# A change to a kernel

A Trainium2 kernel in Tile for eight cores. Each change is traced through the code before it is run; then its result is given, and at the end why.

## The inputs

From the reference program:

~~~python
kernel_name = 'mk_cond_resid_d4_seqx_r8_66fecd'
~~~

The reference program's inputs, by name, type and shape, before any split over the cores:

~~~text
x: bfloat16 [64, 32, 256]
cond_2048: bfloat16 [64, 256]
L0_cond_ada_w: bfloat16 [256, 1536]
L0_cond_ada_b: bfloat16 [1536]
L0_cond_qkv_w: bfloat16 [256, 6144]
L0_cond_qkv_b: bfloat16 [6144]
L0_cond_out_w: bfloat16 [2048, 256]
L0_cond_out_b: bfloat16 [256]
L0_cond_ffn_w1: bfloat16 [256, 1024]
L0_cond_ffn_b1: bfloat16 [1024]
L0_cond_ffn_w2: bfloat16 [1024, 256]
L0_cond_ffn_b2: bfloat16 [256]
L1_cond_W_ih: bfloat16 [256, 768]
L1_cond_W_hh: bfloat16 [256, 768]
L1_cond_b_ih: bfloat16 [768]
L1_cond_b_hh: bfloat16 [768]
L2_cond_rms_weight: bfloat16 [256]
L2_cond_Wk: bfloat16 [256, 256]
L2_cond_Wo: bfloat16 [256, 256]
L2_cond_ln_gamma: bfloat16 [256]
L2_cond_ln_beta: bfloat16 [256]
L3_cond_coupling: bfloat16 [256, 256]
L3_cond_bias: bfloat16 [256]
~~~

## The kernel

This version passes the check below. Parts that the changes do not touch are left out, as marked.

~~~python
import math
import concourse.bass as bass
import concourse.tile as tile
from concourse import mybir
from concourse.masks import make_identity
F32 = mybir.dt.float32
BF16 = mybir.dt.bfloat16
ACT = mybir.ActivationFunctionType
ALU = mybir.AluOpType
AX = mybir.AxisListType
PE, DVE, ACTE, POOL = (mybir.EngineType.PE, mybir.EngineType.DVE, mybir.EngineType.Activation, mybir.EngineType.Pool)
DT = 0.01
A1 = 0.5 * DT
EPS_FHN = 0.08
ALPHA = 0.7
BETA = 0.8
# ... lines 17 to 286 stand in the diff
            nc.vector.memset(nz[:], 0.0)
            hb = lw.tile([128, 32], BF16, name="hb")
            hf = lw.tile([128, 32], F32, name="hf")
            nc.vector.tensor_copy(hb[:, 1::2].rearrange("p (c b) -> p c b", c=2), cown)
            nc.vector.tensor_copy(hf[:, 1::2].rearrange("p (c b) -> p c b", c=2), cown)
            for t in range(32):
                th, tl = t // 16, t % 16
                hk = [hb[:, 16 * k + 1:16 * k + 16:2] for k in range(2)]
                for c in range(2):
                    for k in range(2):
                        mm(pr_[:, t, c, :], whh[:, k, c * 128:c * 128 + 128], hk[k], False, k == 1)
                for c in range(2):
                    for k in range(2):
                        mm(ph_[th][:, tl, c, :, 0], whh[:, k, 512 + c * 128:512 + c * 128 + 128], hk[k], False, k == 1)
                for c in range(2):
                    for k in range(2):
                        mm(pz_[:, t, c, :], whh[:, k, 256 + c * 128:256 + c * 128 + 128], hk[k], False, k == 1)
                nc.scalar.activation(rz[:, 1::2], pr_[:, t].rearrange("p c b -> p (c b)"), ACT.Sigmoid)
                zz = lw.tile([128, 16, 2], F32, name="zz")
                zt = lw.tile([128, 16], F32, name="zt")
                pzt = pz_[:, t].rearrange("p c b -> p (c b)")
                nc.scalar.activation(zt[:], pzt, ACT.Sigmoid)
                nc.scalar.activation(zz[:, :, 0], pzt, ACT.Sigmoid, scale=-1.0)
                so = ps_[t % 2][:, :32]
                nc.vector.tensor_tensor_scan(so, rz[:], ph_[th][:, tl].rearrange("p c b w -> p (c b w)"), 0.0, ALU.mult, ALU.add)
                nc.vector.tensor_tensor(zz[:, :, 1], zt[:], hf[:, 1::2], ALU.mult)
                nc.scalar.activation(nz[:, 1::2], so[:, 1::2], ACT.Tanh)
                hb = lw.tile([128, 32], BF16, name="hb")
                hf = lw.tile([128, 32], F32, name="hf")
                zzf = zz[:].rearrange("p n w -> p (n w)")
                nc.vector.tensor_tensor_scan(hb[:], nz[:], zzf, 0.0, ALU.mult, ALU.add)
                nc.vector.tensor_tensor_scan(hf[:], nz[:], zzf, 0.0, ALU.mult, ALU.add)
                nc.gpsimd.tensor_tensor(x2s[:, :, :, t], x1s[:, :, :, t], hf[:, 1::2].rearrange("p (c b) -> p c b", c=2), ALU.add)
        x3s = cp.tile([128, 2, 8, 32], F32, name="x3s")
        E = cp.tile([128, 2, 8, 32], F32, name="E")
        with tc.psum_pool(name="ps2", bufs=4) as pp, tc.sbuf_pool(name="l2", bufs=1) as lp:
            def bank(n=512):
                return pp.tile([128, n], F32, name="bank", tag="bank")
            qrow = lp.tile([128, 2], F32, name="qrow")
            nc.vector.tensor_tensor(qrow[:], V[:, R_C1:R_C1 + 2], V[:, R_RMS:R_RMS + 2], ALU.mult)
            qbc = lp.tile([128, 2, 128], BF16, name="qbc")
            nc.vector.tensor_copy(qbc[:], qrow[:].unsqueeze(2).broadcast_to([128, 2, 128]))
            blk = lp.tile([128, 2, 64], F32, name="blk")
            blkb = lp.tile([128, 2, 64], BF16, name="blkb")
            nc.vector.tensor_reduce(blk[:], x2s[:].rearrange("p c b (n f) -> p c (b n) f", f=4), AX.X, ALU.add)
            nc.vector.tensor_copy(blkb[:], blk[:])
            pk = bank()
            for m in range(2):
                for k in range(2):
                    mm(pk[:, m * 64:(m + 1) * 64], wT[:, 0, k, m * 128:(m + 1) * 128], blkb[:, k, :], k == 0, k == 1)
# ... lines 337 to 340 left out
            nc.scalar.activation(k2[:], pkv, ACT.Square)
            psc = bank()
            for m in range(2):
                mm(psc[:, :64], qbc[:, m, :], kb[:, m, :], m == 0, m == 1)
            pms = bank()
            for m in range(2):
                mm(pms[:, :64], ones[:], k2[:, m, :], m == 0, m == 1)
            lr = lp.tile([128, 64], F32, name="lr")
            rr = lp.tile([128, 64], F32, name="rr")
            nc.scalar.activation(lr[:], pms[:, :64], ACT.Ln, bias=eps6[:], scale=1.0 / 256)
            nc.scalar.activation(rr[:], lr[:], ACT.Exp, scale=-0.5)
            scs = lp.tile([128, 8, 8], F32, name="scs")
            nc.vector.tensor_tensor(scs[:].rearrange("p b n -> p (b n)"), psc[:, :64], rr[:], ALU.mult)
            mx = lp.tile([128, 8], F32, name="mx2")
            nc.vector.tensor_reduce(mx[:], scs[:], AX.X, ALU.max)
            nc.vector.tensor_tensor(scs[:], scs[:], mx[:].unsqueeze(2).broadcast_to([128, 8, 8]), ALU.subtract)
            ex = lp.tile([128, 8, 8], F32, name="ex2")
            nc.scalar.activation(ex[:], scs[:], ACT.Exp)
            sm = lp.tile([128, 8], F32, name="sm2")
            nc.vector.tensor_reduce(sm[:], ex[:], AX.X, ALU.add)
            rs = lp.tile([128, 8], F32, name="rs2")
            nc.vector.reciprocal(rs[:], sm[:])
            at = lp.tile([128, 2, 8], F32, name="at")
            for c in range(2):
                wb = lp.tile([128, 8, 8], F32, name=f"wb{c}")
                nc.vector.tensor_tensor(wb[:], ex[:], blk[:, c, :].rearrange("p (b n) -> p b n", n=8), ALU.mult)
                nc.vector.tensor_reduce(at[:, c, :], wb[:], AX.X, ALU.add)
            atb = lp.tile([128, 2, 8], BF16, name="atb")
            nc.vector.tensor_tensor(atb[:], at[:], rs[:].unsqueeze(1).broadcast_to([128, 2, 8]), ALU.mult)
            pj = bank()
            for m in range(2):
                for k in range(2):
                    mm(pj[:, m * 8:(m + 1) * 8], wT[:, 1, k, m * 128:(m + 1) * 128], atb[:, k, :], k == 0, k == 1)
            y = lp.tile([128, 2, 256], F32, name="y2")
            yb = lp.tile([128, 2, 256], BF16, name="yb")
            for m in range(2):
                nc.vector.tensor_tensor(y[:, m].rearrange("p (b t) -> p b t", t=32), x2s[:, m], pj[:, m * 8:(m + 1) * 8].unsqueeze(2).broadcast_to([128, 8, 32]), ALU.add)
                nc.scalar.copy(yb[:, m], y[:, m])
            pm = bank()
            for m in range(2):
                mm(pm[:, :256], ones[:], yb[:, m, :], m == 0, m == 1)
            mub = lp.tile([128, 256], F32, name="mub2")
            nc.scalar.mul(mub[:], pm[:, :256], 1.0 / 256)
            yc = lp.tile([128, 2, 256], F32, name="yc")
            sq = lp.tile([128, 2, 256], BF16, name="sq2")
            for m in range(2):
                nc.vector.tensor_tensor(yc[:, m, :], y[:, m, :], mub[:], ALU.subtract)
                nc.scalar.activation(sq[:, m, :], yc[:, m, :], ACT.Square)
            pvv = bank()
            for m in range(2):
                mm(pvv[:, :256], ones[:], sq[:, m, :], m == 0, m == 1)
            l2 = lp.tile([128, 256], F32, name="l2")
            r2 = lp.tile([128, 256], F32, name="r2")
            nc.scalar.activation(l2[:], pvv[:, :256], ACT.Ln, bias=eps6[:], scale=1.0 / 256)
            nc.scalar.activation(r2[:], l2[:], ACT.Exp, scale=-0.5)
            eb = lp.tile([128, 2], F32, name="eb")
            nc.vector.tensor_scalar(eb[:], V[:, R_L3B:R_L3B + 2], -SHIFT, None, ALU.add)
            for m in range(2):
                t1 = lp.tile([128, 256], F32, name=f"t1_{m}")
                nc.vector.tensor_tensor(t1[:], yc[:, m, :], r2[:], ALU.mult)
                t2 = lp.tile([128, 256], F32, name=f"t2_{m}")
                nc.vector.tensor_scalar(t2[:], t1[:], V[:, R_GAM + m:R_GAM + m + 1], V[:, R_BET + m:R_BET + m + 1], ALU.mult, ALU.add)
                nc.vector.tensor_tensor(x3s[:, m].rearrange("p b t -> p (b t)"), t2[:], x2s[:, m].rearrange("p b t -> p (b t)"), ALU.add)
                nc.vector.tensor_scalar(E[:, m], x3s[:, m], eb[:, m:m + 1], None, ALU.add)
        def scaled(name, src, v, shape):
            t_ = cp.tile(shape, BF16, name=name)
            nc.gpsimd.tensor_scalar(t_[:], src, v, None, ALU.mult)
            return t_
        wC = wT[:, 2]
        wC2 = scaled("wC2", wT[:, 2], 2.0, [128, 2, 256])
        wC3 = wT3
        wC6 = scaled("wC6", wT3[:], 2.0, [128, 2, 256])
        n3ident = scaled("n3ident", ident[:], -3.0, [128, 128])
        n15ident = scaled("n15ident", ident[:], -1.5, [128, 128])
        def quad(name, c1, c3):
            q = cp.tile([128, 16, 4], F32, name=name)
# ... lines 417 to 421 left out
        qd1 = quad("qd1", A1 / 81.0, -A1 / 3.0)
        qd2 = quad("qd2", 2 * A1 / 81.0, -2 * A1 / 3.0)
        WMAX = A1 * (CLAMP ** 3 / 3.0 - CLAMP)
        KB = KAPPA * BETA
        with tc.psum_pool(name="ps3", bufs=1) as pp, \
                tc.sbuf_pool(name="l3", bufs=1) as lp, tc.sbuf_pool(name="l3w", bufs=3) as lw:
            TB = [pp.tile([128, 512], F32, name=f"TB{i}") for i in range(3)]
            SB = [pp.tile([128, 512], F32, name=f"SB{i}") for i in range(3)]
            pt = pp.tile([128, 1024], BF16, name="pt")
# ... lines 431 to 437 left out
            for dst, k, eng in ((AE3b, 3.0, nc.vector), (AE6, 6.0, nc.vector)):
                eng.tensor_scalar(dst[:].rearrange("p t (c b) -> p t c b", c=2), ev, k * A1, None, ALU.mult)
            def new(name, dt=F32, bufs=None):
                return lw.tile([128, 16], dt, name=name, bufs=bufs) if bufs else lw.tile([128, 16], dt, name=name)
            def d3(ap):
                return ap.unsqueeze(2).broadcast_to([128, ap.shape[1], 3])
            def inj(i, w, src, start=False, which="ts"):
                if "t" in which:
                    mm(tb[i], w[:], src, start, True)
                if "s" in which:
                    mm(sb[i][:, :, 1:4], w[:], d3(src), start, True)
            def couple(i, w, T, which):
                for m in range(2):
                    for k in range(2):
                        l = w[:, k, m * 128:(m + 1) * 128]
                        r = T[:, k * 8:k * 8 + 8]
                        if which == "t":
                            mm(tb[i][:, m * 8:m * 8 + 8], l, r, False, True)
                        else:
                            mm(sb[i][:, m * 8:m * 8 + 8, 1:4], l, d3(r), False, True)
            def tanh(src):
                T = new("T", BF16, 6)
                nc.scalar.activation(T[:], src, ACT.Tanh, scale=third)
                return T
            def scan(src, q):
                w = lw.tile([128, 16, 4], BF16, name="w", bufs=6)
                nc.vector.tensor_tensor_scan(w[:].rearrange("p n w -> p (n w)"), q[:].rearrange("p n w -> p (n w)"), src.rearrange("p n w -> p (n w)"), 0.0, ALU.add, ALU.mult)
                return w
            def clip(name, src, lo, hi, dt=F32):
                o = new(name, dt)
                nc.vector.tensor_scalar(o[:], src, lo, hi, ALU.max, ALU.min)
                return o
            def stt(name, in0, s, in1, dt=F32):
                o = new(name, dt)
                nc.vector.scalar_tensor_tensor(o[:], in0, s, in1, ALU.mult, ALU.add)
# ... lines 473 to 477 left out
            def amul(name, src, v, dt=F32):
                o = new(name, dt)
                nc.scalar.mul(o[:], src, v)
# ... lines 481 to 483 left out
            def emit_out(t, qf):
                nonlocal OT
                if t % 16 == 0:
                    OT = lw.tile([128, 2, 8, 16], BF16, name="OT", bufs=2)
                nc.gpsimd.tensor_tensor(OT[:, :, :, t % 16], c16(qf[:]), x3s[:, :, :, t], ALU.add)
            def send(t):
                for c in range(2):
                    nc.tensor.transpose(pt[:, c * 128:(c + 1) * 128], OT[:, c].rearrange("p b t -> p (b t)"), ident[:])
                mine = lw.tile([128, 256], BF16, name="mine", bufs=2)
                every = lw.tile([128, 8, 256], BF16, name="every", bufs=2)
                nc.vector.tensor_copy(mine[:], pt[:, :256])
# ... lines 495 to 502 left out
            N = 2
            P_LO, P_HI = 6 * A1 * (-CLAMP - SHIFT), 6 * A1 * (CLAMP - SHIFT)
            with tc.manual_schedule(engines={PE, DVE, ACTE}):
# ... lines 506 to 516 left out
                for t in range(32):
                    last = t == 31
                    T1 = tanh(tb[N])
                    w1 = scan(sb[N], qd1)
# ... lines 521 to 537 left out
                    m2 = ptt("m2", u6l[:], s2[:], ALU.subtract)
# ... lines 539 to 547 left out
                    w2 = scan(sb[0], qd1)
# ... lines 549 to 589 left out
~~~

## The check

Each version is built for the chip and then run in the instruction-level simulator with its race detector on. The run must end, and the outputs must be finite and agree with the reference within bounds. A version can fail by a data race, a semaphore race, a deadlock, NaN or inf, wrong values, a read of memory that it has not written, or a refusal by the build. The simulator fills memory that was never written with NaN and refuses most reads of bytes that still belong to an earlier tile. Tile gives a tile its slot at its first write; tiles of one tag take their slots in the order in which the code first writes them, while other ready work may be reordered; a deadlock over slots is found when the kernel is built.

## Change 1, to the kernel above

~~~diff
--- before.py
+++ after.py
@@ -17,270 +17,349 @@
 CLAMP = 20.0
 SHIFT = ALPHA / BETA
 KAPPA = 0.5 * DT * EPS_FHN
-R_ADA, R_QKV, R_OUT, R_F1, R_F2, R_RMS, R_GAM, R_BET, R_L3B, R_C1, R_OWN, R_END = 0, 12, 60, 62, 70, 72, 74, 76, 78, 80, 82, 98
+A_ADA, A_QKV, A_OWN, A_END = 0, 12, 60, 76
+R_OUT, R_F2, R_RMS, R_GAM, R_BET, R_L3B, R_C1, R_END = 0, 2, 4, 6, 8, 10, 12, 14
 def input_shard_spec():
     return {"x": (("core_a", "core_b", "hbm"), None, None)}
 def kernel(tc, ins, outs):
     nc = tc.nc
     out = outs[0]
-    pid = nc.sync.partition_id()
+    pid = nc.scalar.partition_id()
     with tc.sbuf_pool(name="const", bufs=1) as cp, tc.sbuf_pool(name="work", bufs=2) as wp:
-        vrows = cp.tile([128, 128], BF16, name="vrows")
+        ident = cp.tile([128, 128], BF16, name="ident")
+        make_identity(nc, ident[:])
+        rowsA = cp.tile([A_END, 128], BF16, name="rowsA")
+        rowsB = cp.tile([R_END, 128], BF16, name="rowsB")
         x_tok = cp.tile([128, 2, 256], BF16, name="x_tok")
         nc.sync.dma_start(out=x_tok[:], in_=ins["x"][:, :, :].rearrange("(g b) t d -> (b t) g d", g=2))
-        def vload(eng, row, n, src):
-            eng.dma_start(out=vrows[row:row + n, :], in_=src)
-        nc.sync.dma_start(out=vrows[R_OWN:R_OWN + 16, :], in_=ins["cond_2048"][bass.ds(pid * 8, 8), :].rearrange("b (c p) -> (b c) p", p=128))
-        ada_w = cp.tile([128, 2, 1536], BF16, name="ada_w")
-        nc.scalar.dma_start(out=ada_w[:], in_=ins["L0_cond_ada_w"][:, :].rearrange("(k p) m -> p k m", p=128))
-        vload(nc.gpsimd, R_ADA, 12, ins["L0_cond_ada_b"][:].rearrange("(r p) -> r p", p=128))
-        vload(nc.gpsimd, R_QKV, 48, ins["L0_cond_qkv_b"][:].rearrange("(r p) -> r p", p=128))
-        for row, n, key in ((R_OUT, 2, "L0_cond_out_b"), (R_F1, 8, "L0_cond_ffn_b1"), (R_F2, 2, "L0_cond_ffn_b2"),
-                            (R_RMS, 2, "L2_cond_rms_weight"), (R_GAM, 2, "L2_cond_ln_gamma"), (R_BET, 2, "L2_cond_ln_beta"),
-                            (R_L3B, 2, "L3_cond_bias")):
-            vload(nc.gpsimd, row, n, ins[key][:].rearrange("(r p) -> r p", p=128))
-        vload(nc.gpsimd, R_C1, 2, ins["cond_2048"][1, :].rearrange("(r p) -> r p", p=128))
-        qkv_w = cp.tile([128, 2, 6144], BF16, name="qkv_w")
-        qsrc = ins["L0_cond_qkv_w"][:, :].rearrange("(k p) m -> p k m", p=128)
-        for i in range(6):
-            e = nc.sync if i % 2 == 0 else nc.scalar
-            e.dma_start(out=qkv_w[:, :, i * 1024:(i + 1) * 1024], in_=qsrc[:, :, i * 1024:(i + 1) * 1024])
+        nc.scalar.dma_start(out=rowsA[A_OWN:A_OWN + 16, :], in_=ins["cond_2048"][bass.ds(pid * 8, 8), :].rearrange("b (c p) -> (b c) p", p=128))
+        nc.sync.dma_start(out=rowsA[A_ADA:A_ADA + 12, :], in_=ins["L0_cond_ada_b"][:].rearrange("(r p) -> r p", p=128))
+        nc.sync.dma_start(out=rowsA[A_QKV:A_QKV + 48, :], in_=ins["L0_cond_qkv_b"][:].rearrange("(r p) -> r p", p=128))
+        asrc = ins["L0_cond_ada_w"][:, :].rearrange("(k p) m -> p k m", p=128)
+        ada_w1 = cp.tile([128, 2, 512], BF16, name="ada_w1")
+        nc.sync.dma_start(out=ada_w1[:], in_=asrc[:, :, 0:512])
+        qkv_w = [cp.tile([128, 2, 3, 512], BF16, name=f"qkv_w{i}") for i in range(4)]
+        qsrc = ins["L0_cond_qkv_w"][:, :].rearrange("(k p) (w m) -> p k w m", p=128, w=3)
+        wnat = cp.tile([128, 3, 2, 256], BF16, name="wnat")
         out_w = cp.tile([128, 16, 256], BF16, name="out_w")
-        nc.sync.dma_start(out=out_w[:], in_=ins["L0_cond_out_w"][:, :].rearrange("(h p) m -> p h m", p=128))
+        for i in range(4):
+            for w in (1, 0, 2):
+                nc.sync.dma_start(out=qkv_w[i][:, :, w, :], in_=qsrc[:, :, w, i * 512:(i + 1) * 512])
+            if i == 1:
+                for j, key in enumerate(("L2_cond_Wk", "L2_cond_Wo", "L3_cond_coupling")):
+                    nc.sync.dma_start(out=wnat[:, j], in_=ins[key][:, :].rearrange("(k p) m -> p k m", p=128))
+            if i == 2:
+                nc.sync.dma_start(out=out_w[:], in_=ins["L0_cond_out_w"][:, :].rearrange("(h p) m -> p h m", p=128))
+        ada_w2 = cp.tile([128, 2, 1024], BF16, name="ada_w2")
+        nc.sync.dma_start(out=ada_w2[:], in_=asrc[:, :, 512:1536])
         w1 = cp.tile([128, 2, 1024], BF16, name="w1")
-        nc.scalar.dma_start(out=w1[:], in_=ins["L0_cond_ffn_w1"][:, :].rearrange("(k p) m -> p k m", p=128))
+        nc.sync.dma_start(out=w1[:], in_=ins["L0_cond_ffn_w1"][:, :].rearrange("(k p) m -> p k m", p=128))
         w2 = cp.tile([128, 8, 256], BF16, name="w2")
         nc.sync.dma_start(out=w2[:], in_=ins["L0_cond_ffn_w2"][:, :].rearrange("(k p) m -> p k m", p=128))
         wih = cp.tile([128, 2, 768], BF16, name="wih")
-        nc.scalar.dma_start(out=wih[:], in_=ins["L1_cond_W_ih"][:, :].rearrange("(k p) m -> p k m", p=128))
+        nc.sync.dma_start(out=wih[:], in_=ins["L1_cond_W_ih"][:, :].rearrange("(k p) m -> p k m", p=128))
         whh = cp.tile([128, 2, 768], BF16, name="whh")
         nc.sync.dma_start(out=whh[:], in_=ins["L1_cond_W_hh"][:, :].rearrange("(k p) m -> p k m", p=128))
+        for row, key in ((R_OUT, "L0_cond_out_b"), (R_F2, "L0_cond_ffn_b2"), (R_RMS, "L2_cond_rms_weight"),
+                         (R_GAM, "L2_cond_ln_gamma"), (R_BET, "L2_cond_ln_beta"), (R_L3B, "L3_cond_bias")):
+            nc.gpsimd.dma_start(out=rowsB[row:row + 2, :], in_=ins[key][:].rearrange("(r p) -> r p", p=128))
+        nc.gpsimd.dma_start(out=rowsB[R_C1:R_C1 + 2, :], in_=ins["cond_2048"][1, :].rearrange("(r p) -> r p", p=128))
+        b1row = cp.tile([1, 1024], BF16, name="b1row")
+        nc.gpsimd.dma_start(out=b1row[:], in_=ins["L0_cond_ffn_b1"][:].unsqueeze(0))
         brow = cp.tile([1, 2, 768], BF16, name="brow")
         nc.gpsimd.dma_start(out=brow[:, 0, :], in_=ins["L1_cond_b_ih"][:].unsqueeze(0))
         nc.gpsimd.dma_start(out=brow[:, 1, :], in_=ins["L1_cond_b_hh"][:].unsqueeze(0))
-        wnat = cp.tile([128, 3, 2, 256], BF16, name="wnat")
-        for i, key in enumerate(("L2_cond_Wk", "L2_cond_Wo", "L3_cond_coupling")):
-            nc.scalar.dma_start(out=wnat[:, i], in_=ins[key][:, :].rearrange("(k p) m -> p k m", p=128))
-        ident = cp.tile([128, 128], BF16, name="ident")
-        make_identity(nc, ident[:])
-        nident = cp.tile([128, 128], BF16, name="nident")
-        nc.gpsimd.tensor_scalar(nident[:], ident[:], -1.0, None, ALU.mult)
-        nident2 = cp.tile([128, 128], BF16, name="nident2")
-        nc.gpsimd.tensor_scalar(nident2[:], ident[:], -2.0, None, ALU.mult)
         ones = cp.tile([128, 128], BF16, name="ones")
         nc.vector.memset(ones[:], 1.0)
+        eps6 = cp.tile([128, 1], F32, name="eps6")
+        nc.vector.memset(eps6[:], 1e-6)
         ones1 = cp.tile([1, 256], BF16, name="ones1")
         nc.vector.memset(ones1[:], 1.0)
-        eps6 = cp.tile([128, 1], F32, name="eps6")
-        nc.vector.memset(eps6[:], 1e-6)
-        V = cp.tile([128, 98], F32, name="V")
-        xT = cp.tile([128, 2, 256], F32, name="xT")
+        junk = cp.tile([128, 4], F32, name="junk")
+        VA = cp.tile([128, A_END], F32, name="VA")
+        V = cp.tile([128, R_END], F32, name="V")
         wT = cp.tile([128, 3, 2, 256], BF16, name="wT")
         wT3 = cp.tile([128, 2, 256], BF16, name="wT3")
+        ada1 = cp.tile([128, 4, 8], F32, name="ada1")
+        ada2 = cp.tile([128, 8, 8], F32, name="ada2")
+        x1s = cp.tile([128, 2, 8, 32], F32, name="x1s")
+        x1b = cp.tile([128, 2, 256], BF16, name="x1b")
+        x2s = cp.tile([128, 2, 8, 32], F32, name="x2s")
+        cown = VA[:, A_OWN:A_OWN + 16].rearrange("p (b c) -> p c b", c=2)
         def mm(o, l, r, start, stop):
             nc.tensor.matmul(o, l, r, start=start, stop=stop, skip_group_check=True)
-        with tc.psum_pool(name="ps0", bufs=8) as pp, tc.sbuf_pool(name="l0", bufs=1) as lp:
+        with tc.psum_pool(name="ps0", bufs=5) as pp, tc.psum_pool(name="ps0b", bufs=1) as pb, tc.sbuf_pool(name="l0", bufs=1) as lp:
             def bank(dt=F32, n=512):
                 return pp.tile([128, n], dt, name="bank", tag="bank")
-            pv = bank(BF16, 1024)
-            nc.tensor.transpose(pv[:, :98], vrows[:98, :], ident[:98, :98])
-            nc.vector.tensor_copy(V[:], pv[:, :98])
-            condT = lp.tile([128, 2, 8], BF16, name="condT")
-            nc.vector.tensor_copy(condT[:].rearrange("p c b -> p b c"), pv[:, R_OWN:R_OWN + 16].rearrange("p (b c) -> p b c", c=2))
+            py = pb.tile([128, 2, 256], F32, name="py")
+            for i in range(9):
+                mm(py[:].rearrange("p m n -> p (m n)")[:, :128], ones[:], ones[:], True, True)
             xn = lp.tile([128, 2, 256], BF16, name="xn")
             mv = lp.tile([128, 2, 2], F32, name="mv")
             for g in range(2):
                 st = wp.tile([128, 6], F32, name="st")
                 nc.vector.bn_stats(st[:], x_tok[:, g, :])
                 nc.vector.bn_aggr(mv[:, g, :], st[:])
-            lnv = lp.tile([128, 2], F32, name="lnv")
+            sd = lp.tile([128, 2], F32, name="sd")
             rstd = lp.tile([128, 2], F32, name="rstd")
-            nc.scalar.activation(lnv[:], mv[:, :, 1], ACT.Ln, bias=eps6[:], scale=1.0)
-            nc.scalar.activation(rstd[:], lnv[:], ACT.Exp, scale=-0.5)
+            nc.scalar.activation(sd[:], mv[:, :, 1], ACT.Sqrt, bias=eps6[:], scale=1.0)
+            nc.scalar.activation(junk[:, 0:2], sd[:], ACT.Exp, scale=-1.0)
+            nc.vector.reciprocal(rstd[:], sd[:])
             for g in range(2):
                 nc.vector.tensor_scalar(xn[:, g, :], x_tok[:, g, :], mv[:, g, 0:1], rstd[:, g:g + 1], ALU.subtract, ALU.mult)
-            pa = bank()
-            pav = pa[:, :96].rearrange("p (m b) -> p m b", b=8)
-            for m in range(12):
-                for k in range(2):
-                    mm(pav[:, m, :], ada_w[:, k, m * 128:(m + 1) * 128], condT[:, k, :], k == 0, k == 1)
-            ada = cp.tile([128, 12, 8], F32, name="ada")
-            nc.vector.tensor_tensor(ada[:], pav, V[:, R_ADA:R_ADA + 12].unsqueeze(2).broadcast_to([128, 12, 8]), ALU.add)
-            for s in (2, 8):
-                nc.vector.tensor_scalar(ada[:, s:s + 2, :], ada[:, s:s + 2, :], 1.0, None, ALU.add)
-            def bct(ap):
-                return ap.unsqueeze(2).broadcast_to([128, 8, 32])
+            pv = bank(BF16, 1024)
+            nc.tensor.transpose(pv[:, :A_END], rowsA[:], ident[:A_END, :A_END])
+            condT = lp.tile([128, 2, 8], BF16, name="condT")
+            nc.vector.tensor_copy(condT[:].rearrange("p c b -> p b c"), pv[:, A_OWN:A_OWN + 16].rearrange("p (b c) -> p b c", c=2))
+            nc.vector.tensor_copy(VA[:], pv[:, :A_END])
+            bvb = lp.tile([128, 16], BF16, name="bvb")
+            nc.vector.tensor_copy(bvb[:], pv[:, A_QKV + 32:A_QKV + 48])
+            def ada_mm(w, n):
+                pa = bank()
+                pav = pa[:, :n * 8].rearrange("p (m b) -> p m b", b=8)
+                for m in range(n):
+                    for k in range(2):
+                        mm(pav[:, m, :], w[:, k, m * 128:(m + 1) * 128], condT[:, k, :], k == 0, k == 1)
+                return pav
+            def bc8(ap, n):
+                return ap.unsqueeze(2).broadcast_to([128, n, 8])
+            pav = ada_mm(ada_w1, 4)
+            nc.vector.tensor_tensor(ada1[:, 0:2], pav[:, 0:2], bc8(VA[:, 0:2], 2), ALU.add)
+            nc.vector.scalar_tensor_tensor(ada1[:, 2:4], pav[:, 2:4], 1.0, bc8(VA[:, 2:4], 2), ALU.add, ALU.add)
             pxn = bank(BF16, 1024)
-            px = bank(BF16, 1024)
             for c in range(2):
                 for g in range(2):
                     o = c * 256 + g * 128
                     nc.tensor.transpose(pxn[:, o:o + 128], xn[:, g, c * 128:(c + 1) * 128], ident[:])
-                    nc.tensor.transpose(px[:, o:o + 128], x_tok[:, g, c * 128:(c + 1) * 128], ident[:])
-            nc.scalar.copy(xT[:].rearrange("p c k -> p (c k)"), px[:, :512])
             x1T = lp.tile([128, 2, 256], BF16, name="x1T")
-            for c in range(2):
-                tmp = wp.tile([128, 8, 32], F32, name="tmpa")
-                nc.vector.tensor_tensor(tmp[:], pxn[:, c * 256:(c + 1) * 256].rearrange("p (b t) -> p b t", t=32), bct(ada[:, 2 + c, :]), ALU.mult)
-                nc.vector.tensor_tensor(x1T[:, c, :].rearrange("p (b t) -> p b t", t=32), tmp[:], bct(ada[:, c, :]), ALU.add)
-            for i in range(3):
-                pw = bank(BF16, 1024)
-                for c in range(2):
-                    for k in range(2):
-                        nc.tensor.transpose(pw[:, c * 256 + k * 128:c * 256 + (k + 1) * 128], wnat[:, i, k, c * 128:(c + 1) * 128], ident[:])
-                if i < 2:
-                    nc.scalar.copy(wT[:, i].rearrange("p c m -> p (c m)"), pw[:, :512])
-                else:
-                    nc.scalar.mul(wT[:, i].rearrange("p c m -> p (c m)"), pw[:, :512], A1)
-                    nc.scalar.mul(wT3[:].rearrange("p c m -> p (c m)"), pw[:, :512], 3 * A1)
-            qT = lp.tile([128, 16, 256], BF16, name="qT")
-            kT = lp.tile([128, 16, 256], BF16, name="kT")
-            vv = lp.tile([128, 2, 2048], BF16, name="vv")
-            cnt = 0
-            for base, dst in ((0, qT), (2048, kT)):
-                for h2 in range(8):
-                    pq = bank()
-                    for j in range(2):
-                        h = h2 * 2 + j
-                        for k in range(2):
-                            mm(pq[:, j * 256:(j + 1) * 256], qkv_w[:, k, base + h * 128:base + (h + 1) * 128], x1T[:, k, :], k == 0, k == 1)
-                    r = R_QKV + (base // 128) + h2 * 2
-                    if cnt % 2 == 0:
-                        nc.vector.tensor_tensor(dst[:, h2 * 2:h2 * 2 + 2, :], pq[:].rearrange("p (j n) -> p j n", j=2),
-                                                V[:, r:r + 2].unsqueeze(2).broadcast_to([128, 2, 256]), ALU.add)
-                    else:
+            tmp0 = lp.tile([128, 8, 32], F32, name="tmp0")
+            nc.vector.tensor_tensor(tmp0[:], pxn[:, 0:256].rearrange("p (b t) -> p b t", t=32), ada1[:, 2, :].unsqueeze(2).broadcast_to([128, 8, 32]), ALU.mult)
+            nc.vector.tensor_tensor(x1T[:, 0, :].rearrange("p (b t) -> p b t", t=32), tmp0[:], ada1[:, 0, :].unsqueeze(2).broadcast_to([128, 8, 32]), ALU.add)
+            tmp1 = lp.tile([128, 256], BF16, name="tmp1")
+            nc.scalar.copy(tmp1[:], pxn[:, 256:512])
+            tmp2 = lp.tile([128, 8, 32], F32, name="tmp2")
+            nc.vector.tensor_tensor(tmp2[:], tmp1[:].rearrange("p (b t) -> p b t", t=32), ada1[:, 3, :].unsqueeze(2).broadcast_to([128, 8, 32]), ALU.mult)
+            nc.vector.tensor_tensor(x1T[:, 1, :].rearrange("p (b t) -> p b t", t=32), tmp2[:], ada1[:, 1, :].unsqueeze(2).broadcast_to([128, 8, 32]), ALU.add)
+            attnT = lp.tile([128, 16, 256], BF16, name="attnT")
+            xT = lp.tile([128, 2, 256], F32, name="xT")
+            sc = 128 ** -0.5
+            def project(hg):
+                W = qkv_w[hg]
+                kT = wp.tile([128, 4, 256], BF16, name="kT")
+                qT = wp.tile([128, 4, 256], BF16, name="qT")
+                vv = wp.tile([128, 2, 512], BF16, name="vv")
+                for w, dst in ((1, kT), (0, qT)):
+                    for h2 in range(2):
+                        pq = bank()
                         for j in range(2):
-                            nc.scalar.activation(dst[:, h2 * 2 + j, :], pq[:, j * 256:(j + 1) * 256], ACT.Identity, bias=V[:, r + j:r + j + 1], scale=1.0)
-                    cnt += 1
-            for n in range(4):
+                            h = h2 * 2 + j
+                            for k in range(2):
+                                mm(pq[:, j * 256:(j + 1) * 256], W[:, k, w, h * 128:(h + 1) * 128], x1T[:, k, :], k == 0, k == 1)
+                        o = dst[:, h2 * 2:h2 * 2 + 2, :]
+                        if w == 1:
+                            nc.scalar.copy(o.rearrange("p j n -> p (j n)"), pq[:])
+                        else:
+                            r = A_QKV + hg * 4 + h2 * 2
+                            nc.vector.tensor_tensor(o, pq[:].rearrange("p (j n) -> p j n", j=2), VA[:, r:r + 2].unsqueeze(2).broadcast_to([128, 2, 256]), ALU.add)
+                return kT, qT, vv
+            def project_v(hg, vv):
                 for g in range(2):
                     pq = bank()
                     for k in range(2):
-                        mm(pq[:], x1T[:, k, g * 128:(g + 1) * 128], qkv_w[:, k, 4096 + n * 512:4096 + (n + 1) * 512], k == 0, k == 1)
-                    if g == 0:
-                        nc.vector.tensor_copy(vv[:, g, n * 512:(n + 1) * 512], pq[:])
+                        mm(pq[:], x1T[:, k, g * 128:(g + 1) * 128], qkv_w[hg][:, k, 2, :], k == 0, k == 1)
+                    nc.scalar.copy(vv[:, g, :], pq[:])
+            def scores(hg, kT, qT):
+                ps = bank()
+                psv = ps[:, :256].rearrange("p (n t) -> p n t", t=32)
+                for g in range(2):
+                    for h in range(4):
+                        for j in range(4):
+                            tk = g * 128 + j * 32
+                            mm(psv[32 * j:32 * j + 32, g * 4 + h, :], qT[:, h, tk:tk + 32], kT[:, h, tk:tk + 32], True, True)
+                mx = wp.tile([128, 8], F32, name="mx")
+                nc.vector.tensor_reduce(mx[:], psv, AX.X, ALU.max)
+                sh = wp.tile([128, 8, 32], F32, name="sh")
+                nc.vector.tensor_tensor(sh[:], psv, mx[:].unsqueeze(2).broadcast_to([128, 8, 32]), ALU.subtract)
+                ex = wp.tile([128, 8, 32], F32, name="ex")
+                nc.scalar.activation(ex[:], sh[:], ACT.Exp, scale=sc)
+                sm = wp.tile([128, 8], F32, name="sm")
+                nc.vector.tensor_reduce(sm[:], ex[:], AX.X, ALU.add)
+                rs = wp.tile([128, 8], F32, name="rs")
+                nc.vector.reciprocal(rs[:], sm[:])
+                pr = wp.tile([128, 8, 32], BF16, name="pr")
+                nc.vector.tensor_tensor(pr[:], ex[:], rs[:].unsqueeze(2).broadcast_to([128, 8, 32]), ALU.mult)
+                pT = wp.tile([128, 256], BF16, name="pT")
+                nc.vector.transpose(pT[:], pr[:].rearrange("p n t -> p (n t)"))
+                return pT, ex
+            def values(hg, vv, pT):
+                po = [pb.tile([128, 512], F32, name=f"po{i}", tag=f"po{i}") for i in range(2)]
+                for j in range(4):
+                    for g in range(2):
+                        for h in range(4):
+                            n = g * 4 + h
+                            o = (j // 2) * 256 + n * 32
+                            mm(po[j % 2][:, o:o + 32], vv[32 * j:32 * j + 32, g, h * 128:(h + 1) * 128], pT[32 * j:32 * j + 32, n * 32:n * 32 + 32], True, True)
+                for j in range(4):
+                    src = po[j % 2][:, (j // 2) * 256:(j // 2) * 256 + 256].rearrange("p (g h t) -> p g h t", g=2, h=4)
+                    dst = attnT[:, hg * 4:hg * 4 + 4, :].rearrange("p h (g j t) -> p g j h t", g=2, j=4)[:, :, j]
+                    if j % 2 == 0:
+                        nc.vector.tensor_copy(dst, src)
                     else:
-                        nc.scalar.copy(vv[:, g, n * 512:(n + 1) * 512], pq[:])
-            attnT = lp.tile([128, 16, 256], BF16, name="attnT")
-            sc = 128 ** -0.5
+                        nc.scalar.copy(dst, src)
+            def project_out(hg, first, last):
+                for g in range(2):
+                    for m in range(2):
+                        for h in range(4 * hg, 4 * hg + 4):
+                            mm(py[:, m, g * 128:(g + 1) * 128], out_w[:, h, m * 128:(m + 1) * 128], attnT[:, h, g * 128:(g + 1) * 128],
+                               first and h == 4 * hg and g == 0 and m == 0, last and h == 15)
+            st_ = {}
+            for hg in range(4):
+                kT, qT, vv = project(hg)
+                pT, ex = scores(hg, kT, qT)
+                project_v(hg, vv)
+                st_[hg] = (vv, pT)
+                if hg > 0:
+                    values(hg - 1, *st_[hg - 1])
+                if hg == 1:
+                    px = bank(BF16, 1024)
+                    for c in range(2):
+                        for g in range(2):
+                            o = c * 256 + g * 128
+                            nc.tensor.transpose(px[:, o:o + 128], x_tok[:, g, c * 128:(c + 1) * 128], ident[:])
+                    nc.scalar.copy(xT[:].rearrange("p c k -> p (c k)"), px[:, :512])
+                if hg == 2:
+                    for i in range(3):
+                        pw = bank(BF16, 1024)
+                        for c in range(2):
+                            for k in range(2):
+                                nc.tensor.transpose(pw[:, c * 256 + k * 128:c * 256 + (k + 1) * 128], wnat[:, i, k, c * 128:(c + 1) * 128], ident[:])
+                        if i < 2:
+                            nc.scalar.copy(wT[:, i].rearrange("p c m -> p (c m)"), pw[:, :512])
+                        else:
+                            nc.scalar.mul(wT[:, i].rearrange("p c m -> p (c m)"), pw[:, :512], A1)
+                            nc.scalar.mul(wT3[:].rearrange("p c m -> p (c m)"), pw[:, :512], 3 * A1)
+                if hg == 3:
+                    pvb = bank(BF16, 1024)
+                    nc.tensor.transpose(pvb[:, :R_END], rowsB[:], ident[:R_END, :R_END])
+                    nc.vector.tensor_copy(V[:], pvb[:, :R_END])
+                    pav2 = ada_mm(ada_w2, 8)
+                    nc.vector.tensor_tensor(ada2[:], pav2, bc8(VA[:, 4:12], 8), ALU.add)
+                    nc.vector.tensor_scalar(ada2[:, 4:6], ada2[:, 4:6], 1.0, None, ALU.add)
+                    pbv = bank()
+                    for m in range(2):
+                        for h in range(16):
+                            mm(pbv[:, m:m + 1], out_w[:, h, m * 128:(m + 1) * 128], bvb[:, h:h + 1], h == 0, h == 15)
+                    ob = lp.tile([128, 2], F32, name="ob")
+                    nc.vector.tensor_tensor(ob[:], pbv[:, 0:2], V[:, R_OUT:R_OUT + 2], ALU.add)
+                    og = lp.tile([128, 2, 8], F32, name="og")
+                    nc.vector.tensor_tensor(og[:], ada2[:, 0:2], bc8(ob[:], 2), ALU.mult)
+                    og2 = lp.tile([128, 2, 8], F32, name="og2")
+                    nc.vector.tensor_tensor(og2[:], ada2[:, 6:8], bc8(V[:, R_F2:R_F2 + 2], 2), ALU.mult)
+                    xg = lp.tile([128, 2, 8, 32], F32, name="xg")
+                    xg2 = lp.tile([128, 2, 8, 32], F32, name="xg2")
+                    b4 = lambda ap: ap.unsqueeze(3).broadcast_to([128, 2, 8, 32])
+                    x4 = xT[:].rearrange("p c (b t) -> p c b t", t=32)
+                    nc.gpsimd.tensor_tensor(xg[:], x4, b4(og[:]), ALU.add)
+                    nc.gpsimd.tensor_tensor(xg2[:], x4, b4(og2[:]), ALU.add)
+                    nc.gpsimd.tensor_tensor(xg2[:], xg2[:], xg[:], ALU.add)
+                    for i in range(3):
+                        project_out(i, i == 0, False)
+            values(3, *st_[3])
+            nc.scalar.activation(junk[:, 2:4], ex[:, 0, 0:2], ACT.Sqrt)
+            project_out(3, False, True)
+            moff = lp.tile([128, 128], BF16, name="moff")
+            nc.gpsimd.memset(moff[:], -1.0 / 256)
+            mdiag = lp.tile([128, 128], BF16, name="mdiag")
+            nc.gpsimd.tensor_tensor(mdiag[:], ident[:], moff[:], ALU.add)
+            def half(ap, g):
+                return ap.rearrange("p c (b t) -> p c b t", t=32)[:, :, 4 * g:4 * g + 4]
+            def bh(ap, g):
+                return ap[:, :, 4 * g:4 * g + 4].unsqueeze(3).broadcast_to([128, 2, 4, 32])
+            def flat(t_):
+                return t_[:].rearrange("p c b t -> p c (b t)")
+            hh = [{}, {}]
             for g in range(2):
-                ps = bank()
-                psv = ps[:].rearrange("p (h t) -> p h t", t=32)
-                for h in range(16):
+                d = hh[g]
+                t1 = lp.tile([128, 2, 4, 32], F32, name=f"t1_{g}")
+                nc.vector.tensor_tensor(t1[:], half(py[:], g), bh(ada2[:, 0:2], g), ALU.mult)
+                xrb = lp.tile([128, 2, 4, 32], BF16, name=f"xrb{g}")
+                nc.vector.tensor_tensor(xrb[:], t1[:], xg[:, :, 4 * g:4 * g + 4], ALU.add)
+                xx = lp.tile([128, 2, 4, 32], F32, name=f"xx{g}")
+                nc.gpsimd.tensor_tensor(xx[:], t1[:], xg2[:, :, 4 * g:4 * g + 4], ALU.add)
+                pc = bank()
+                pcv = pc[:, :256].rearrange("p (c n) -> p c n", c=2)
+                for m in range(2):
+                    mm(pcv[:, m], mdiag[:], flat(xrb)[:, m], True, False)
+                    mm(pcv[:, m], moff[:], flat(xrb)[:, 1 - m], False, True)
+                sq = lp.tile([128, 2, 128], BF16, name=f"sq{g}")
+                nc.scalar.activation(sq[:], pcv, ACT.Square)
+                pq = bank()
+                for m in range(2):
+                    mm(pq[:, :128], ones[:], sq[:, m], m == 0, m == 1)
+                xs = lp.tile([128, 2, 4, 32], F32, name=f"xs{g}")
+                nc.vector.tensor_tensor(xs[:], pc[:, :256].rearrange("p (c b t) -> p c b t", c=2, b=4), bh(ada2[:, 4:6], g), ALU.mult)
+                sd2 = lp.tile([128, 128], F32, name=f"sd2{g}")
+                nc.scalar.activation(sd2[:], pq[:, :128], ACT.Sqrt, bias=eps6[:], scale=1.0 / 256)
+                rs2 = lp.tile([128, 128], F32, name=f"rs2{g}")
+                nc.vector.reciprocal(rs2[:], sd2[:])
+                t2 = lp.tile([128, 2, 4, 32], F32, name=f"t2_{g}")
+                nc.vector.tensor_tensor(flat(t2), flat(xs), rs2[:].unsqueeze(1).broadcast_to([128, 2, 128]), ALU.mult)
+                x2T = lp.tile([128, 2, 4, 32], BF16, name=f"x2T{g}")
+                nc.vector.tensor_tensor(x2T[:], t2[:], bh(ada2[:, 2:4], g), ALU.add)
+                d.update(xx=xx, x2T=x2T)
+            for g in range(2):
+                d = hh[g]
+                gl = lp.tile([128, 8, 128], BF16, name=f"gl{g}")
+                for m4 in range(2):
+                    pf = bank()
                     for j in range(4):
-                        tk = g * 128 + j * 32
-                        mm(psv[32 * j:32 * j + 32, h, :], qT[:, h, tk:tk + 32], kT[:, h, tk:tk + 32], True, True)
-                mx = wp.tile([128, 16], F32, name="mx")
-                nc.vector.tensor_reduce(mx[:], psv, AX.X, ALU.max)
-                sh = wp.tile([128, 16, 32], F32, name="sh")
-                nc.vector.tensor_tensor(sh[:], psv, mx[:].unsqueeze(2).broadcast_to([128, 16, 32]), ALU.subtract)
-                ex = wp.tile([128, 16, 32], F32, name="ex")
-                nc.scalar.activation(ex[:], sh[:], ACT.Exp, scale=sc)
-                sm = wp.tile([128, 16], F32, name="sm")
-                nc.vector.tensor_reduce(sm[:], ex[:], AX.X, ALU.add)
-                rs = wp.tile([128, 16], F32, name="rs")
-                nc.vector.reciprocal(rs[:], sm[:])
-                pr = wp.tile([128, 16, 32], BF16, name="pr")
-                nc.vector.tensor_tensor(pr[:], ex[:], rs[:].unsqueeze(2).broadcast_to([128, 16, 32]), ALU.mult)
-                pT = wp.tile([128, 512], BF16, name="pT")
-                nc.vector.transpose(pT[:], pr[:].rearrange("p h t -> p (h t)"))
-                po = [bank() for _ in range(4)]
-                for h in range(16):
-                    for j in range(4):
-                        mm(po[j][:, h * 32:(h + 1) * 32], vv[32 * j:32 * j + 32, g, h * 128:(h + 1) * 128], pT[32 * j:32 * j + 32, h * 32:(h + 1) * 32], True, True)
-                for j in range(4):
-                    tk = g * 128 + j * 32
-                    nc.vector.tensor_tensor(attnT[:, :, tk:tk + 32], po[j][:].rearrange("p (h t) -> p h t", t=32),
-                                            V[:, R_QKV + 32:R_QKV + 48].unsqueeze(2).broadcast_to([128, 16, 32]), ALU.add)
-            py = bank()
-            for m in range(2):
-                for h in range(16):
-                    mm(py[:, m * 256:(m + 1) * 256], out_w[:, h, m * 128:(m + 1) * 128], attnT[:, h, :], h == 0, h == 15)
-            xr = lp.tile([128, 2, 256], F32, name="xr")
-            xrb = lp.tile([128, 2, 256], BF16, name="xrb")
-            for m in range(2):
-                t1 = wp.tile([128, 8, 32], F32, name="tmpa")
-                nc.vector.scalar_tensor_tensor(t1[:], py[:, m * 256:(m + 1) * 256].rearrange("p (b t) -> p b t", t=32), V[:, R_OUT + m:R_OUT + m + 1],
-                                               bct(ada[:, 4 + m, :]), ALU.add, ALU.mult)
-                nc.vector.tensor_tensor(xr[:, m, :], t1[:].rearrange("p b t -> p (b t)"), xT[:, m, :], ALU.add)
-                nc.scalar.copy(xrb[:, m, :], xr[:, m, :])
-            pm = bank()
-            for m in range(2):
-                mm(pm[:, :256], ones[:], xrb[:, m, :], m == 0, m == 1)
-            xc = lp.tile([128, 2, 256], F32, name="xc")
-            sq = lp.tile([128, 2, 256], BF16, name="sq")
-            mub = lp.tile([128, 256], F32, name="mub")
-            nc.scalar.mul(mub[:], pm[:, :256], 1.0 / 256)
-            for m in range(2):
-                nc.vector.tensor_tensor(xc[:, m, :], xr[:, m, :], mub[:], ALU.subtract)
-                nc.scalar.activation(sq[:, m, :], xc[:, m, :], ACT.Square)
-            pvv = bank()
-            for m in range(2):
-                mm(pvv[:, :256], ones[:], sq[:, m, :], m == 0, m == 1)
-            lnv2 = lp.tile([128, 256], F32, name="lnv2")
-            rst2 = lp.tile([128, 256], F32, name="rst2")
-            nc.scalar.activation(lnv2[:], pvv[:, :256], ACT.Ln, bias=eps6[:], scale=1.0 / 256)
-            nc.scalar.activation(rst2[:], lnv2[:], ACT.Exp, scale=-0.5)
-            x2T = lp.tile([128, 2, 256], BF16, name="x2T")
-            for m in range(2):
-                t1 = wp.tile([128, 256], F32, name="tmpb")
-                t2 = wp.tile([128, 8, 32], F32, name="tmpa")
-                nc.vector.tensor_tensor(t1[:], xc[:, m, :], rst2[:], ALU.mult)
-                nc.vector.tensor_tensor(t2[:], t1[:].rearrange("p (b t) -> p b t", t=32), bct(ada[:, 8 + m, :]), ALU.mult)
-                nc.vector.tensor_tensor(x2T[:, m, :].rearrange("p (b t) -> p b t", t=32), t2[:], bct(ada[:, 6 + m, :]), ALU.add)
-            gl = lp.tile([128, 8, 256], BF16, name="gl")
-            for m2 in range(4):
-                pf = bank()
-                for j in range(2):
-                    m = m2 * 2 + j
-                    for k in range(2):
-                        mm(pf[:, j * 256:(j + 1) * 256], w1[:, k, m * 128:(m + 1) * 128], x2T[:, k, :], k == 0, k == 1)
-                for j in range(2):
-                    m = m2 * 2 + j
-                    nc.scalar.activation(gl[:, m, :], pf[:, j * 256:(j + 1) * 256], ACT.Gelu, bias=V[:, R_F1 + m:R_F1 + m + 1], scale=1.0)
-            pf2 = bank()
-            for m in range(2):
-                for k in range(8):
-                    mm(pf2[:, m * 256:(m + 1) * 256], w2[:, k, m * 128:(m + 1) * 128], gl[:, k, :], k == 0, k == 7)
-            xx = lp.tile([128, 2, 256], F32, name="xx")
-            nc.vector.tensor_tensor(xx[:], xT[:], xr[:], ALU.add)
-            x1s = cp.tile([128, 2, 8, 32], F32, name="x1s")
-            x1b = cp.tile([128, 2, 256], BF16, name="x1b")
-            for m in range(2):
-                t1 = wp.tile([128, 8, 32], F32, name="tmpa")
-                nc.vector.scalar_tensor_tensor(t1[:], pf2[:, m * 256:(m + 1) * 256].rearrange("p (b t) -> p b t", t=32), V[:, R_F2 + m:R_F2 + m + 1],
-                                               bct(ada[:, 10 + m, :]), ALU.add, ALU.mult)
-                nc.vector.tensor_tensor(x1s[:, m].rearrange("p b t -> p (b t)"), t1[:].rearrange("p b t -> p (b t)"), xx[:, m, :], ALU.add)
-                nc.scalar.copy(x1b[:, m, :], x1s[:, m].rearrange("p b t -> p (b t)"))
-        x2s = cp.tile([128, 2, 8, 32], F32, name="x2s")
-        cown = V[:, R_OWN:R_OWN + 16].rearrange("p (b c) -> p c b", c=2)
+                        m = m4 * 4 + j
+                        o = pf[:, j * 128:(j + 1) * 128]
+                        mm(o, b1row[:, m * 128:(m + 1) * 128], ones1[:, :128], j == 0, False)
+                        for k in range(2):
+                            mm(o, w1[:, k, m * 128:(m + 1) * 128], flat(d["x2T"])[:, k], False, k == 1)
+                    nc.scalar.activation(gl[:, m4 * 4:m4 * 4 + 4].rearrange("p m n -> p (m n)"), pf[:], ACT.Gelu)
+                d["gl"] = gl
+            for g in range(2):
+                d = hh[g]
+                pf2 = bank()
+                for m in range(2):
+                    for k in range(8):
+                        mm(pf2[:, m * 128:(m + 1) * 128], w2[:, k, m * 128:(m + 1) * 128], d["gl"][:, k], k == 0, k == 7)
+                t3 = lp.tile([128, 2, 4, 32], F32, name=f"t3_{g}")
+                nc.vector.tensor_tensor(t3[:], pf2[:, :256].rearrange("p (c b t) -> p c b t", c=2, b=4), bh(ada2[:, 6:8], g), ALU.mult)
+                nc.vector.tensor_tensor(half(x1b[:], g), t3[:], d["xx"][:], ALU.add)
+                nc.gpsimd.tensor_tensor(x1s[:, :, 4 * g:4 * g + 4], t3[:], d["xx"][:], ALU.add)
+        nident = cp.tile([128, 128], BF16, name="nident")
+        nc.gpsimd.tensor_scalar(nident[:], ident[:], -1.0, None, ALU.mult)
+        nident2 = cp.tile([128, 128], BF16, name="nident2")
+        nc.gpsimd.tensor_scalar(nident2[:], ident[:], -2.0, None, ALU.mult)
         with tc.psum_pool(name="ps1", bufs=1) as pp, tc.sbuf_pool(name="l1", bufs=1) as lp, tc.sbuf_pool(name="l1w", bufs=3) as lw:
             pr_ = pp.tile([128, 32, 2, 8], F32, name="pr_")
             pz_ = pp.tile([128, 32, 2, 8], F32, name="pz_")
             ph_ = [pp.tile([128, 16, 2, 8, 2], F32, name=f"ph{i}") for i in range(2)]
             ps_ = [pp.tile([128, 512], F32, name=f"ps{i}") for i in range(2)]
-            for gate, pt in ((0, pr_), (1, pz_)):
-                for c in range(2):
-                    col = gate * 256 + c * 128
-                    o = pt[:, :, c, :].rearrange("p t b -> p b t")
-                    rhs = [x1b[:, k, :].rearrange("p (b t) -> p b t", t=32) for k in range(2)]
-                    mm(o, wih[:, 0, col:col + 128], rhs[0], c == 0, False)
-                    mm(o, wih[:, 1, col:col + 128], rhs[1], False, False)
-                    on = ones1[:].rearrange("o (b t) -> o b t", t=32)
-                    mm(o, brow[:, 0, col:col + 128], on, False, False)
-                    mm(o, brow[:, 1, col:col + 128], on, False, True)
-            for th in range(2):
-                first = True
-                for c in range(2):
-                    col = 512 + c * 128
-                    oi = ph_[th][:, :, c, :, 1].rearrange("p t b -> p b t")
-                    oh = ph_[th][:, :, c, :, 0].rearrange("p t b -> p b t")
-                    on = ones1[:, :128].rearrange("o (b t) -> o b t", t=16)
-                    for k in range(2):
-                        mm(oi, wih[:, k, col:col + 128], x1b[:, k, :].rearrange("p (b t) -> p b t", t=32)[:, :, th * 16:th * 16 + 16], first, False)
-                        first = False
-                    mm(oi, brow[:, 0, col:col + 128], on, False, False)
-                    mm(oh, brow[:, 1, col:col + 128], on, False, True)
+            on32 = ones1[:].rearrange("o (b t) -> o b t", t=32)
+            on16 = ones1[:, :128].rearrange("o (b t) -> o b t", t=16)
+            xv = x1b[:].rearrange("p c (b t) -> p c b t", t=32)
+            rzv = [(pr_[:, :, c, :].rearrange("p t b -> p b t"), c * 128) for c in range(2)] + \
+                  [(pz_[:, :, c, :].rearrange("p t b -> p b t"), 256 + c * 128) for c in range(2)]
+            nv = [(th, ph_[th][:, :, c, :, 1].rearrange("p t b -> p b t"), ph_[th][:, :, c, :, 0].rearrange("p t b -> p b t"), 512 + c * 128, c)
+                  for th in range(2) for c in range(2)]
+            for i, (o, col) in enumerate(rzv):
+                mm(o, brow[:, 0, col:col + 128], on32, i % 2 == 0, False)
+                mm(o, brow[:, 1, col:col + 128], on32, False, False)
+            for th, oi, oh, col, c in nv:
+                mm(oi, brow[:, 0, col:col + 128], on16, c == 0, False)
+                mm(oh, brow[:, 1, col:col + 128], on16, False, False)
+            for g in range(2):
+                bs = slice(4 * g, 4 * g + 4)
+                for o, col in rzv:
+                    for k in range(2):
+                        mm(o[:, bs], wih[:, k, col:col + 128], xv[:, k, bs], False, False)
+                for th, oi, oh, col, c in nv:
+                    for k in range(2):
+                        mm(oi[:, bs], wih[:, k, col:col + 128], xv[:, k, bs, th * 16:th * 16 + 16], False, False)
             rz = lp.tile([128, 32], F32, name="rz")
             nz = lp.tile([128, 32], F32, name="nz")
             nc.vector.memset(rz[:], 0.0)
~~~

### Trace

1. The diff in order.
- Row constants split into `A_*` (76 rows) and `R_*` (14 rows); `pid` moves to the scalar queue.
- Loads: `rowsA`, `rowsB`, `ada_w1`/`ada_w2`, four `qkv_w{i}` tiles and `b1row` replace the old tiles; most DMAs go on sync. `VA` joins `V`.
- PSUM: `ps0` becomes 5 `bank` slots; `ps0b` holds `py`, `po0`, `po1`. Nine warm-up matmuls write `py`.
- LayerNorm 1: Sqrt plus reciprocal; `junk` writes steer table loads.
- Adaptive terms split into `ada1` and `ada2`.
- Attention is blocked by four heads (`hg`); the K bias leaves the projection and the V bias leaves the copies into `attnT`, and `pbv`/`ob`/`og` appear.
- `values` uses two PSUM tiles for four `j`; `project_out` accumulates into `py` across `hg`.
- Second norm by `mdiag`/`moff`, FFN by halves `g`, bias by `b1row`.
- `nident`, `nident2` move later. The GRU prefill puts biases first, then inputs by half.

2. Row coverage. `rowsA` is written at 60..75 (cond), 0..11 (ada) and 12..59 (qkv): all 76. `rowsB` gets two rows at 0, 2, 4, 6, 8, 10 and 12: all 14. The transposes produce 76 and 14 bf16 columns. Both counts are even and start at 0, so the paired 2-byte writes the Trainium skill describes for transposes (PSUM page) land in place. Printed later reads (`R_C1`, `R_RMS`, `R_L3B`, `R_GAM`, `R_BET`) exist; `cown` reads `VA[:, 60:76]`. Lines 431 to 437 are left out and are not judged.

3. PSUM space. A `bank` is 512 F32 or 1024 BF16, which is 2 KiB; five of them, plus `py` (2*256*4 = 2048 B), `po0` and `po1`, make 8 banks. That fits exactly. SBUF: the four `qkv_w` tiles take 4*6144 = 24576 B, equal to the old 2*6144*2 B, while full-size `qT`, `kT`, `vv` shrink. Space does not grow materially.

4. Do the warm-up sums leak into `py`? They set bits on columns 0..127. `project_out(0, True, False)` has start true only at h=0, g=0, m=0, which clears the bank's bits. The first writes at m=1 g=0, m=0 g=1 and m=1 g=1 find clear bits and overwrite; h=1.. adds. For hg=1,2,3 `first` is false, so all four regions accumulate to h=15. No other start enters `py`. All 512 columns are written before `half(py[:], g)` is read.

5. First projection. `ada1[:,0:2]` is shift and `ada1[:,2:4]` is (pav+1)+bias. `x1T` chunk 0 uses rows 2 and 0, chunk 1 rows 3 and 1; `tmp1` copies bf16 values exactly. For hg=0 q bias rows are 12..15, for hg=2 20..23, for hg=3 24..27. Source columns are `w*2048 + i*512`, so head `4*hg+h` is selected.

6. Is dropping the K bias wrong? (q+bq)·bk is constant over keys, and the row maximum and softmax cancel it. The V bias passes weights that sum to 1, so its contribution is out_w^T bv: `bvb` takes columns 44..59, `pbv` sums all 16 heads and `ob` adds the output bias. Values agree.

7. Slots over hg. `vv` has 2 buffers and is first written in `project_v`. At hg=2 `vv(2)` reuses the slot of `vv(0)`, last read by `values(0)` during hg=1. `pT` follows the same count: `pT(2)` follows `values(0)` in order. `po0`/`po1` at `values(1)` wait for the copies of `values(0)`, whose only need is `attnT`. `bank` tiles are each drained by one or two reads with no need for a later slot. No cycle appears.

8. Indices of `values`. For hg trip 0, j=0, g=0, h=0, o=0; for j=3, g=1, h=3, o = 256+224 = 480, ending at 512. `pT[32j.., n*32..]` holds key by query after the 32x32 transpose, and `vv[32j.., g, h*128..]` holds the same keys. `dst` has shape p g h t, and `src` is grouped (g h t). Match.

9. Can row tiles collide? `mm(po[j % 2][:, o:o + 32], vv[32 * j:...` puts row tiles 0 and 2 in `po0`, 1 and 3 in `po1`. The Trainium skill (PSUM page) says different row tiles may not write one bank at once and software must keep them apart. The old loop gave each `j` its own bank. Here `j` is outermost: eight matmuls to `po0`, eight to `po1`, then eight from row tile 64. Adjacent matmuls from different row tiles always target different banks. The TensorE page says matmuls start and end in program order. The first j=2 matmul starts after all eight j=1 matmuls have started; these share a row tile and stream 32 columns each, at least 7*32 = 224 cycles after the first of them, which itself cannot end before the last j=0 one. Overlap is implausible in time, though no semaphore separates them; a detector that ignores queue order and timing could object. This stays a residual risk, not a proven fault.

10. Other groups in shared banks. In `scores`, column tiles on disjoint quadrants never accumulate. In `pc`, m=0 finishes both matmuls before m=1 starts with start true; only bits are lost. In `pf`, only j=0 starts; j=1..3 overwrite on cleared bits with the bias, then add k=0,1. `pbv` and `pf2` finish one column group before the next start.

11. Norm arithmetic. `mdiag` is 1-1/256 = 255/256, eight significant bits, exact in bf16; off-diagonals and `moff` are -1/256. The result is x_m minus the mean over 256 channels. Rounding x to bf16 first costs about one bf16 step, comparable with the bf16 `x2T`. The sum of squares is scaled by 1/256, then Sqrt and reciprocal. `ada2` indices 0..1 gate, 2..3 shift, 4..5 scale plus 1, 6..7 second gate equal old 4..11.

12. Residual. `xg = xT+og`, `xg2 = (xT+og2)+xg`, so `xx = t1+xg2` is xT + xr + gate2*b2. Adding `pf2*ada2[6:8]` equals the old result. GpSimd operands there (`xT`, `og`, `og2`, `xg`, `t1`, `xg2`, `t3`, `xx`, `x1s`) are all SBUF. Each VectorE operation there has at most one PSUM tensor (`py`, `pc`, `pf2`, `pav2`, `pbv`).

13. GRU prefill. `rzv` i=0 and i=2 start `pr_` and `pz_`; i=1,3 overwrite clear bits. `nv` starts at c==0 in each `ph_[th]`, then `oh` and c=1 overwrite. Halves g=0 and g=1 cover b 0..3 and 4..7, shapes [128,4,32] and [128,4,16] on both sides. All input sums then add to the biases, and the recurrence adds with start false. `rz`, `nz` setup is unchanged.

14. `junk` is written at 0:2 and 2:4 and never read; `ex` after the loop is the hg=3 tile, positive, so Sqrt is finite. `nident` has no printed reader before its new position.

15. Weighing: index, accumulation and algebra checks close. The riskiest new access is the j=2 write to `po0`, separated from j=0 by the eight `po1` matmuls of the j-outer loop. A pass is expected, with a bank conflict report as the main alternative.

Verdict before the run: it passes the check (chance of passing: 77 in 100).

### Result

The version failed with a data race.

~~~text
concourse.bass_interp.WorkerRaceCondition: Worker process crashed during simulation: 1 (exit code 1), 2 (exit code 1), 3 (exit code 1), 4 (exit code 1), 5 (exit code 1), 6 (exit code 1), 7 (exit code 1), 8 (exit code 1)
Worker 1 raised bass_rust.PsumBankConflict: PSUM bank conflict (core 0): PE WRITE(po0_408) and the earlier PE WRITE(po0_408) both use PSUM bank 6, partitions 0-31, and nothing orders them: the earlier instruction is PE instruction #268 and engine PE is only synchronized with PE instructions through #180. PSUM collision: two Tensor Engine matmuls from different row tiles (stationary operands at SBUF partitions 0 and 64, tiling mode 32x128) write the same PSUM bank quadrant (partitions 0-127 and 0-127) without ordering. The PE array runs different row tiles of one tiling mode concurrently; on tr [cut]
Prior Instruction I-417 :  PE Matmult out=[dt.float32@po0_408_set+224:[[512, 128], [1, 32]]] in=[dt.bfloat16@pT_316_set+224:[[256, 32], [1, 32]], dt.bfloat16@vv_246_set+896:[[1024, 32], [1, 128]]] start_tensor_calc=True stop_tensor_calc=True tile_size=(32, 128) tile_position=(0, 0) ldweights=False  layer=timed_kernel
Current Instruction I-426 :  PE Matmult out=[dt.float32@po0_408_set+256:[[512, 128], [1, 32]]] in=[dt.bfloat16@pT_316_set+16384:[[256, 32], [1, 32]], dt.bfloat16@vv_246_set+65536:[[1024, 32], [1, 128]]] start_tensor_calc=True stop_tensor_calc=True tile_size=(32, 128) tile_position=(64, 0) ldweights=False  layer=timed_kernel
Prior Instruction Traceback:
File "kernel.py", line 222, in kernel
values(hg - 1, *st_[hg - 1])
File "kernel.py", line 201, in values
mm(po[j % 2][:, o:o + 32], vv[32 * j:32 * j + 32, g, h * 128:(h + 1) * 128], pT[32 * j:32 * j + 32, n * 32:n * 32 + 32], True, True)
File "kernel.py", line 90, in mm
nc.tensor.matmul(o, l, r
~~~

## Trying a fix

Step 9 found it: I-417 (j=1 is not involved; row tile 0) and I-426 (row tile 64) are its j=0 and j=2 writes, po0_408+224 and +256, bank 6. Queue order is insufficient. Each row tile needs its own bank; two existing `bank` slots supply them.

~~~diff
--- before.py
+++ after.py
@@ -193,13 +193,13 @@
                 return pT, ex
             def values(hg, vv, pT):
-                po = [pb.tile([128, 512], F32, name=f"po{i}", tag=f"po{i}") for i in range(2)]
+                po = [pb.tile([128, 512], F32, name=f"po{i}", tag=f"po{i}") for i in range(2)] + [bank() for _ in range(2)]
                 for j in range(4):
                     for g in range(2):
                         for h in range(4):
                             n = g * 4 + h
-                            o = (j // 2) * 256 + n * 32
-                            mm(po[j % 2][:, o:o + 32], vv[32 * j:32 * j + 32, g, h * 128:(h + 1) * 128], pT[32 * j:32 * j + 32, n * 32:n * 32 + 32], True, True)
+                            o = n * 32
+                            mm(po[j][:, o:o + 32], vv[32 * j:32 * j + 32, g, h * 128:(h + 1) * 128], pT[32 * j:32 * j + 32, n * 32:n * 32 + 32], True, True)
                 for j in range(4):
-                    src = po[j % 2][:, (j // 2) * 256:(j // 2) * 256 + 256].rearrange("p (g h t) -> p g h t", g=2, h=4)
+                    src = po[j][:, :256].rearrange("p (g h t) -> p g h t", g=2, h=4)
                     dst = attnT[:, hg * 4:hg * 4 + 4, :].rearrange("p h (g j t) -> p g j h t", g=2, j=4)[:, :, j]
                     if j % 2 == 0:
~~~

Four live tiles give the four row tiles separate banks, and a slot is rewritten only after its copy. PSUM stays at eight banks: five `bank` slots, `py`, `po0`, `po1`. Two `bank` slots are now held until copies that need only `attnT`, so a slot deadlock is unlikely. Columns 0..255 of each tile are written before being read. The main remaining risk is a second fault in the later stages, which the failed run had not reached. Chance of passing: 82 in 100.

The patched version passed the check.

The pass confirms that four tiles in four banks end the conflict, in `po1` (j=1, j=3) as well. It cures the fault and adds no order between the row tiles. During `values`, two of the five `bank` slots are lent out, so fewer are free for other stages. "Each row tile needs its own bank" is too strong: a wait would also do. No other printed place needs it. The patched version was not run on a chip.

## Why change 1 failed

The deciding rule is in the message and the Trainium skill's PSUM page: different row tiles of one tiling mode may not write one bank × quadrant at once, disjoint columns included, and software must order them. Before the change, `po = [bank() for _ in range(4)]` with `po[j]` kept them apart.

On a chip, the skill measured error 1004 at four or more columns for such writes; these have 32. Whether eight intervening matmuls keep this pair apart in time was not run, so harm here is unclear although the hazard is real.

The trace in hindsight. Step 9 went wrong. It found the pair and quoted the rule, then discounted it to a residual risk with "Overlap is implausible in time, though no semaphore separates them", and step 15 forecast a pass. A cycle estimate was taken for an ordering. The TensorE page's in-order completion does not cover this: the PSUM page asks for synchronization between row tiles in one bank.

Step 9's remark that adjacent matmuls from different row tiles target different banks is true, but adjacency is not the condition.

Step 3's count of 5+1+2 = 8 banks is right. It left no room for two more `po` tags, but the five `bank` slots could lend two, as the patched version does.

To carry over. When a change makes matmuls of one tiling mode whose stationary operands start at different 32-partition rows write one PSUM bank in the same 32-partition quadrant, look for a wait or an explicit drain between the row tiles; other matmuls in between, or disjoint columns, are neither.
